# A change to a kernel

A Trainium2 kernel in Tile for eight cores. Each change is traced through the code before it is run; then its result is given, and at the end why.

## The inputs

From the reference program:

~~~python
kernel_name = 'mk_decoder_preln_d1_seqx_r8_2ab441'
~~~

The reference program's inputs, by name, type and shape, before any split over the cores:

~~~text
x: bfloat16 [4, 256, 128]
ctx_1024: bfloat16 [4, 256, 128]
L0_attn_W_qkv: bfloat16 [3072, 128]
L0_attn_b_qkv: bfloat16 [3072]
L0_attn_W_o: bfloat16 [128, 1024]
L0_attn_b_o: bfloat16 [128]
L0_xattn_Wq: bfloat16 [128, 128]
L0_xattn_bq: bfloat16 [128]
L0_xattn_Wk: bfloat16 [128, 128]
L0_xattn_bk: bfloat16 [128]
L0_xattn_Wv: bfloat16 [128, 128]
L0_xattn_bv: bfloat16 [128]
L0_xattn_Wo: bfloat16 [128, 128]
L0_xattn_bo: bfloat16 [128]
L0_ffn_Wr: bfloat16 [128, 8]
L0_ffn_br: bfloat16 [8]
L0_ffn_W1: bfloat16 [8, 128, 512]
L0_ffn_b1: bfloat16 [8, 512]
L0_ffn_W2: bfloat16 [8, 512, 128]
L0_ffn_b2: bfloat16 [8, 128]
~~~

## The kernel

This version passes the check below.

~~~python
import concourse.tile as tile, concourse.bass as bass
from concourse import mybir
from concourse.replica_groups import get_cc_xor_peer_info
BF = mybir.dt.bfloat16
F32 = mybir.dt.float32
A = mybir.ActivationFunctionType
AX = mybir.AxisListType
ALU = mybir.AluOpType
EPS_RMS = 1.1920929e-07
EPS_LN = 1e-05
ET = mybir.EngineType
I32 = mybir.dt.int32
DEN_LO, DEN_HI = 1.0e-25, 1.0e25
def input_shard_spec():
    return {
        "x": (("core_a", "core_b"), None, None),
        "ctx_1024": (("core_a", "core_b"), None, None),
        "L0_attn_W_qkv": ("hbm", None),
        "L0_attn_b_qkv": ("hbm",),
        "L0_attn_W_o": (None, "hbm"),
    }
def kernel(tc, ins, outs):
    nc = tc.nc
    out = outs[0]
    G = [list(range(8))]
    PE, DVE, ACT, POOL, SP = nc.tensor, nc.vector, nc.scalar, nc.gpsimd, nc.sync
    with tc.sbuf_pool(name="sb", bufs=1) as sb, tc.psum_pool(name="pp", bufs=7) as pp, tc.psum_pool(name="pw", bufs=1) as pw, \
            tc.manual_schedule(engines={ET.PE, ET.DVE, ET.Activation, ET.Pool, ET.SP}):
        def S(name, shape, dt=BF):
            return sb.tile(shape, dt, name=name)
        def bank():
            return pp.tile([128, 512], F32, name="bank")
        def bankb():
            return pp.tile([128, 1024], BF, name="bankb", tag="bank")
        def row(ap):
            return ap.rearrange("(o n) -> o n", o=1)
        def col(ap):
            return ap.rearrange("(p o) -> p o", o=1)
        xt = S("xt", [128, 2, 128])
        wqkv = S("wqkv", [128, 4, 3, 128])
        bq4 = S("bq4", [128, 128, 3])
        ctx = S("ctx", [128, 2, 128])
        wo = S("wo", [128, 4, 128])
        xw = {n: S("x" + n, [128, 128]) for n in ("Wk", "Wv", "Wq", "Wo")}
        xbc = {n: S("x" + n, [128, 1]) for n in ("bq", "bk", "bv")}
        xbo = S("xbo", [1, 128])
        xo = S("xo", [128, 128])
        bo = S("bo", [128, 128])
        wr = S("wr", [128, 8])
        br = S("br", [1, 8])
        b1c = S("b1c", [128, 128])
        b2 = S("b2", [8, 128])
        w1 = S("w1", [128, 8, 512])
        w2 = S("w2", [128, 8, 4, 128])
        zb = S("zb", [128, 512])
        DVE.memset(zb[:], 0.0)
        POOL.memset(bq4[:], 0.0)
        SP.dma_start(out=xt[:], in_=ins["x"][0].rearrange("(b p) d -> p b d", p=128))
        SP.dma_start(out=wqkv[:], in_=ins["L0_attn_W_qkv"].rearrange("(g p c) d -> p g c d", p=128, c=3))
        ACT.dma_start(out=bq4[0:4], in_=ins["L0_attn_b_qkv"].rearrange("(g p c) -> g p c", p=128, c=3))
        ACT.preload_act_table_set("natural_log_exp_and_others")
        ACT.dma_start(out=xbc["bk"][:], in_=col(ins["L0_xattn_bk"]))
        SP.dma_start(out=ctx[:], in_=ins["ctx_1024"][0].rearrange("(b p) d -> p b d", p=128))
        SP.dma_start(out=xw["Wk"][:], in_=ins["L0_xattn_Wk"][:, :])
        SP.dma_start(out=wo[:], in_=ins["L0_attn_W_o"].rearrange("o (g p) -> o g p", p=128))
        SP.dma_start(out=xw["Wv"][:], in_=ins["L0_xattn_Wv"][:, :])
        SP.dma_start(out=b1c[:, 0:32].rearrange("p (e c) -> p e c", c=4), in_=ins["L0_ffn_b1"].rearrange("e (p c) -> p e c", c=4))
        pid = SP.partition_id()
        SP.dma_start(out=xo[:], in_=ins["x"][0].rearrange("(p t) d -> p t d", t=2)[:, bass.ds(pid % 2, 1), :].rearrange("p t d -> p (t d)"))
        SP.dma_start(out=bo[:], in_=ins["L0_attn_b_o"][:].partition_broadcast(128))
        SP.dma_start(out=xbc["bv"][:], in_=col(ins["L0_xattn_bv"]))
        SP.dma_start(out=xbo[:], in_=row(ins["L0_xattn_bo"]))
        SP.dma_start(out=xw["Wo"][:], in_=ins["L0_xattn_Wo"][:, :])
        SP.dma_start(out=xw["Wq"][:], in_=ins["L0_xattn_Wq"][:, :])
        SP.dma_start(out=xbc["bq"][:], in_=col(ins["L0_xattn_bq"]))
        SP.dma_start(out=b2[:], in_=ins["L0_ffn_b2"][:, :])
        SP.dma_start(out=wr[:], in_=ins["L0_ffn_Wr"][:, :])
        SP.dma_start(out=br[:], in_=row(ins["L0_ffn_br"]))
        scratch = pw.tile([128, 512], F32, name="scratch")
        def warm(n, cols=512):
            for _ in range(n):
                PE.matmul(scratch[:, 0:cols], lhsT=zb[:, 0:128], rhs=zb[:, 0:cols], start=True, stop=True)
        mk0 = S("mk0", [128, 2, 256])
        DVE.memset(mk0[:], 0.0)
        epsr = S("epsr", [128, 2], F32)
        POOL.memset(epsr[:, 0:1], EPS_RMS * EPS_LN)
        POOL.memset(epsr[:, 1:2], EPS_LN)
        idf = S("idf", [128, 128], F32)
        POOL.memset(idf[:], 0.0)
        POOL.affine_select(out=idf[:], in_=idf[:], compare_op=ALU.not_equal, fill=1.0, base=0, pattern=[[-1, 128]], channel_multiplier=1)
        idb = S("idb", [128, 128])
        POOL.affine_select(out=mk0[:, :, 0:128], in_=mk0[:, :, 0:128], compare_op=ALU.is_ge, fill=-1.0e30, base=0, pattern=[[0, 2], [1, 128]], channel_multiplier=-1)
        onec = S("onec", [128, 1], F32)
        DVE.memset(onec[:], 1.0)
        ones = S("ones", [1, 128])
        DVE.memset(ones[:], 1.0)
        onesf = S("onesf", [1, 128], F32)
        DVE.memset(onesf[:], 1.0)
        V9 = S("V9", [128, 2, 16, 9])
        DVE.memset(V9[:, :, :, 8:9], 1.0)
        DVE.tensor_copy(idb[:], idf[:])
        pidv = DVE.partition_id()
        POOL.memset(b1c[:, 32:128], 0.0)
        hm = S("hm", [128, 16], F32)
        POOL.memset(hm[:], 1.0)
        POOL.affine_select(out=hm[:], in_=hm[:], compare_op=ALU.is_ge, fill=0.0, base=0, pattern=[[-8, 16]], channel_multiplier=1)
        POOL.affine_select(out=hm[:], in_=hm[:], compare_op=ALU.is_ge, fill=0.0, base=7, pattern=[[8, 16]], channel_multiplier=-1)
        hm4 = S("hm4", [128, 4], F32)
        bkf = S("bkf", [128, 1], F32)
        bqxf = S("bqxf", [128, 1], F32)
        POOL.tensor_copy(bkf[:], xbc["bk"][:])
        POOL.dma_start(out=w1[:], in_=ins["L0_ffn_W1"].rearrange("e d h -> d e h"))
        POOL.dma_start(out=w2[:], in_=ins["L0_ffn_W2"].rearrange("e (p c) d -> p e c d", c=4))
        xb = S("xb", [128, 128], F32)
        POOL.tensor_add(xb[:], xo[:], bo[:])
        def check_rows(d, name):
            n = d.shape[-1]
            c1 = S(name + "c", [128, n], F32)
            c2 = S(name + "d", [128, n], F32)
            cnt = S(name + "n", [128, 1], F32)
            DVE.tensor_scalar(c1[:], d, DEN_LO, None, op0=ALU.is_ge)
            DVE.scalar_tensor_tensor(c2[:], d, DEN_HI, c1[:], op0=ALU.is_le, op1=ALU.mult, accum_out=cnt[:])
            return cnt
        def check_sum(cnt):
            p = bank()
            PE.matmul(p[0:1, 0:1], lhsT=cnt[:], rhs=onec[:], start=True, stop=True)
            return p
        def check_flag(p, n, name):
            fl = S(name, [1, 1], I32)
            DVE.tensor_scalar(fl[:], p[0:1, 0:1], 128.0 * n - 0.5, None, op0=ALU.is_lt)
            return fl
        def load_flag(fl):
            return nc.values_load(fl[0:1, 0:1], engines=(ET.Pool, ET.Activation, ET.PE, ET.DVE), min_val=0, max_val=1,
                                  skip_runtime_bounds_check_because="the flag is the result of a comparison")
        def rstd(mv, name, rms):
            r = S(name, list(mv.shape[:-1]) + [1], F32)
            ACT.activation(r[:], mv[..., 1:2], A.Ln, bias=epsr[:, 0:1] if rms else epsr[:, 1:2], scale=(1.0 + EPS_RMS) if rms else 1.0)
            ACT.activation(r[:], r[:], A.Exp, scale=-0.5)
            return r
        warm(2)
        st = S("st", [128, 2, 6], F32)
        mv = S("mv", [128, 2, 2], F32)
        for b in range(2):
            DVE.bn_stats(st[:, b, :], xt[:, b, :])
        for b in range(2):
            DVE.bn_aggr(mv[:, b, :], st[:, b, :])
        rs = rstd(mv, "rs", True)
        nt = S("nt", [128, 2, 128])
        for b in range(2):
            DVE.tensor_scalar(nt[:, b, :], xt[:, b, :], mv[:, b, 0:1], rs[:, b, :], op0=ALU.subtract, op1=ALU.mult)
        UH = [(0, 2), (1, 3), (4, 6), (5, 7), (0, 2, 4, 6), (1, 3, 5, 7)]
        UN = [256, 256, 256, 256, 128, 128]
        St = [None] * 6
        def smask(u):
            St[u] = bank()
            rhs = mk0[:].rearrange("p a b -> p (a b)") if u < 4 else mk0[:, 0:1, 0:128].to_broadcast([128, 4, 128])
            PE.matmul(St[u][:], lhsT=idb[:], rhs=rhs, start=True, stop=False)
        WT = [S(f"WT{c}", [128, 4, 128]) for c in range(3)]
        def wtrans(c):
            p = bankb()
            for g in range(4):
                PE.transpose(p[:, g * 128 : (g + 1) * 128], wqkv[:, g, c, :], idb[:])
            return p
        def flat(t):
            return t[:].rearrange("p a b -> p (a b)")
        qkp = {}
        qkT = {(c, i): S(f"qkT{c}{i}", [128, 2, 256]) for c in range(2) for i in range(2)}
        def qkfill(c, i):
            qkp[c, i] = bank()
            PE.matmul(qkp[c, i][:], lhsT=bq4[:, :, c], rhs=idb[:, 2 * i : 2 * i + 2].unsqueeze(2).to_broadcast([128, 2, 256]), start=True, stop=False)
        def proj(c, i):
            for a in range(2):
                PE.matmul(qkp[c, i][:, a * 256 : (a + 1) * 256], lhsT=WT[c][:, 2 * i + a, :], rhs=nT[:], start=False, stop=(a == 1))
        def qkevac(eng, c, i, sl=slice(0, 256)):
            src = qkp[c, i][:].rearrange("p (a b) -> p a b", a=2)[:, :, sl]
            (ACT.copy if eng is ACT else DVE.tensor_copy)(qkT[c, i][:, :, sl], src)
        def smm(*us):
            for i in range(len(UH[us[0]])):
                for u in us:
                    h, n = UH[u][i], UN[u]
                    g, r = h // 2, slice(64 * (h % 2), 64 * (h % 2) + 64)
                    kb = 0 if u < 4 else 1
                    PE.matmul(St[u][:, i * n : (i + 1) * n], lhsT=qkT[1, g // 2][r, g % 2, kb * 128 : (kb + 1) * 128], rhs=qkT[0, g // 2][r, g % 2, kb * 128 : 256],
                              start=False, stop=(i == len(UH[u]) - 1))
        Eu = [S(f"E{u}", [128, len(UH[u]), UN[u]]) for u in range(6)]
        dens = S("dens", [128, 16], F32)
        UO = [0, 2, 4, 6, 8, 12]
        den = [dens[:, UO[u] : UO[u] + len(UH[u])] for u in range(6)]
        vs = [S(f"vs{u}", [128, len(UH[u]), 64]) for u in range(6)]
        def sexp(u, acc):
            n = UN[u]
            if acc:
                for i in range(len(UH[u])):
                    ACT.activation(Eu[u][:, i, :], St[u][:, i * n : (i + 1) * n], A.Exp, accum_out=dens[:, UO[u] + i : UO[u] + i + 1])
            else:
                ACT.activation(flat(Eu[u]), St[u][:], A.Exp)
        pv = [None, None]
        rec = S("rec", [128, 16], F32)
        def vrec(a, b):
            DVE.reciprocal(rec[:, a:b], dens[:, a:b])
        def vscale(u):
            n = len(UH[u])
            h0 = UH[u][0]
            src = pv[0 if u < 4 else 1][:].rearrange("p (h d) -> p h d", d=64)[:, h0 : h0 + 2 * n - 1 : 2, :]
            DVE.tensor_tensor(vs[u][:], src, rec[:, UO[u] : UO[u] + n].unsqueeze(2).to_broadcast([128, n, 64]), op=ALU.mult)
        smask(0)
        smask(1)
        warm(2)
        pw1 = wtrans(1)
        DVE.tensor_copy(flat(WT[1]), pw1[:, 0:512])
        pw0 = wtrans(0)
        ACT.copy(flat(WT[0]), pw0[:, 0:512])
        pT = bankb()
        for b in range(2):
            PE.transpose(pT[:, b * 128 : (b + 1) * 128], nt[:, b, :], idb[:])
        nT = S("nT", [128, 256])
        DVE.tensor_copy(nT[:], pT[:, 0:256])
        K0, K1 = slice(0, 128), slice(128, 256)
        qkfill(0, 0)
        qkfill(1, 0)
        proj(0, 0)
        proj(1, 0)
        qkevac(ACT, 0, 0)
        qkevac(DVE, 1, 0, K0)
        qkfill(0, 1)
        proj(0, 1)
        qkfill(1, 1)
        smm(0, 1)
        proj(1, 1)
        sexp(0, True)
        sexp(1, True)
        qkevac(DVE, 0, 1)
        qkevac(DVE, 1, 1, K0)
        pw2 = wtrans(2)
        smask(2)
        smask(3)
        DVE.tensor_copy(flat(WT[2]), pw2[:, 0:512])
        pc = bankb()
        for b in range(2):
            PE.transpose(pc[:, b * 128 : (b + 1) * 128], ctx[:, b, :], idb[:])
        cT = S("cT", [128, 256])
        DVE.tensor_copy(cT[:], pc[:, 0:256])
        qkevac(DVE, 1, 0, K1)
        qkevac(DVE, 1, 1, K1)
        DVE.reduce_sum(hm4[:], hm[:].rearrange("p (a j) -> p j a", j=4), axis=AX.X)
        def pvmm(kb):
            pv[kb] = bank()
            for g in range(4):
                PE.matmul(pv[kb][:, g * 128 : (g + 1) * 128], lhsT=idb[:, g : g + 1].to_broadcast([128, 128]), rhs=bq4[:, :, 2], start=(g == 0), stop=False)
            PE.matmul(pv[kb][:], lhsT=nT[:, kb * 128 : (kb + 1) * 128], rhs=flat(WT[2]), start=False, stop=True)
        smm(2, 3)
        sexp(2, True)
        sexp(3, True)
        pk = bank()
        PE.matmul(pk[:, 0:256], lhsT=xw["Wk"][:], rhs=cT[:], start=True, stop=True)
        kc = S("kc", [128, 256])
        pvmm(0)
        smask(4)
        smask(5)
        smm(4, 5)
        sexp(4, False)
        sexp(5, True)
        KX = S("KX", [128, 4, 256])
        def kx():
            for j in range(4):
                POOL.tensor_scalar(KX[:, j, :], kc[:], hm4[:, j : j + 1], None, op0=ALU.mult)
        vrec(0, 4)
        vscale(0)
        vscale(1)
        DVE.tensor_scalar(kc[:], pk[:, 0:256], bkf[:], None, op0=ALU.add)
        vrec(4, 8)
        vscale(2)
        vscale(3)
        kx()
        Wof = S("Wof", [128, 128], F32)
        wrf = S("wrf", [128, 8], F32)
        brf = S("brf", [1, 8], F32)
        b1f = S("b1f", [128, 32], F32)
        for d, t in ((b1f, b1c[:, 0:32]), (Wof, xw["Wo"][:]), (bqxf, xbc["bq"][:]), (wrf, wr[:]), (brf, br[:])):
            POOL.tensor_copy(d[:], t)
        pvmm(1)
        pwo = bankb()
        for g in range(4):
            PE.transpose(pwo[:, g * 128 : (g + 1) * 128], wo[:, g, :], idb[:])
        WoT = S("WoT", [128, 4, 128])
        ACT.copy(flat(WoT), pwo[:, 0:512])
        DVE.reduce_sum(dens[:, 8:12], Eu[4][:], axis=AX.X)
        vrec(8, 12)
        vscale(4)
        pz = [None] * 4
        def zfill(g):
            pz[g] = bank()
            PE.matmul(pz[g][:, 0:256], lhsT=zb[:, 0:128], rhs=zb[:, 0:256], start=True, stop=False)
        def zmm(h, kb):
            g = h // 2
            u = [i for i in range(6) if h in UH[i] and (i < 4) == (kb == 0)][0]
            i = UH[u].index(h)
            o = pz[g][64 * (h % 2) : 64 * (h % 2) + 64, 0:256]
            if kb == 0:
                PE.matmul(o, lhsT=vs[u][:, i, :], rhs=Eu[u][:, i, :], start=False, stop=False)
            else:
                PE.matmul(o[:, 128:256], lhsT=vs[u][:, i, :], rhs=Eu[u][:, i, :], start=False, stop=True)
        for g in range(4):
            zfill(g)
        for h in range(8):
            zmm(h, 0)
        for h in (0, 2, 4, 6):
            zmm(h, 1)
        warm(1)
        vrec(12, 16)
        vscale(5)
        for h in (1, 3, 5, 7):
            zmm(h, 1)
        cnt1 = check_rows(dens[:], "k1")
        pf1 = check_sum(cnt1)
        zT = [S(f"zT{g}", [128, 256]) for g in range(4)]
        part = S("part", [128, 2, 128], F32)
        def zevac():
            for g in range(4):
                (DVE.tensor_copy if g % 2 == 0 else ACT.copy)(zT[g][:], pz[g][:, 0:256])
        po = [None, None]
        def oproj():
            for qb in range(2):
                if po[qb] is None:
                    po[qb] = bank()
            for g in range(4):
                for qb in range(2):
                    PE.matmul(po[qb][:, 0:128], lhsT=zT[g][:, qb::2], rhs=WoT[:, g, :], start=(g == 0), stop=(g == 3))
        zevac()
        fl1 = check_flag(pf1, 16, "fl1")
        warm(1)
        oproj()
        rv1 = load_flag(fl1)
        with tc.If(rv1 > 0):
            nm1 = S("nm1", [128, 16], F32)
            for kb in range(2):
                pvmm(kb)
                for u in range(4) if kb == 0 else (4, 5):
                    n, k = UN[u], len(UH[u])
                    smask(u)
                    smm(u)
                    DVE.tensor_reduce(nm1[:, UO[u] : UO[u] + k], St[u][:].rearrange("p (h q) -> p h q", q=n), axis=AX.X, op=ALU.max, negate=True)
                    for i in range(k):
                        ACT.activation(Eu[u][:, i, :], St[u][:, i * n : (i + 1) * n], A.Exp, bias=nm1[:, UO[u] + i : UO[u] + i + 1], accum_out=dens[:, UO[u] + i : UO[u] + i + 1])
                    vrec(UO[u], UO[u] + k)
                    vscale(u)
            for g in range(4):
                zfill(g)
            for kb in range(2):
                for h in range(8):
                    zmm(h, kb)
            zevac()
            oproj()
        DVE.tensor_copy(part[:, 0, :], po[0][:, 0:128])
        ACT.copy(part[:, 1, :], po[1][:, 0:128])
        recv = S("recv", [128, 128], F32)
        with tc.collective(replica_groups=G, shared_outs=[recv[:]], sems=1, stream="pair") as cc:
            (sem,) = cc.sems
            for arm in tc.SwitchCoreId([ET.Pool], n=128):
                pi = get_cc_xor_peer_info(arm.logical, 1, node_id_4=arm.node_id_4)
                cc.remote_dma(recv[:], part[:, 1 - arm.logical % 2, :], remote_sem=sem, pid=pi.peer_pid, routing_id=pi.peer_routing_id, dma_engine_mask=pi.peer_dma_mask)
                cnt = bin(pi.peer_dma_mask).count("1")
            cc.wait_inc(sem, cnt, acquire=[recv[:]])
        pvv = bank()
        for b in range(2):
            PE.matmul(pvv[:, b * 128 : (b + 1) * 128], lhsT=cT[:, b * 128 : (b + 1) * 128], rhs=xw["Wv"][:], start=True, stop=True)
        pb1 = bankb()
        PE.transpose(pb1[:, 0:128], b1c[:], idb[:])
        b1T = S("b1T", [128, 128])
        ACT.copy(b1T[:], pb1[:, 0:128])
        ACT.copy(V9[:, :, :, 0:8], pvv[:, 0:256].rearrange("p (b h d) -> p b h d", b=2, d=8))
        pcv = bank()
        PE.matmul(pcv[:, 0:128], lhsT=xbc["bv"][:].to_broadcast([128, 128]), rhs=xw["Wo"][:], start=True, stop=False)
        PE.matmul(pcv[:, 0:128], lhsT=ones[:], rhs=xbo[:], start=False, stop=True)
        warm(6)
        x2a = S("x2a", [128, 128], F32)
        DVE.tensor_add(x2a[:], part[:, bass.ds(pidv % 2, 1), :].rearrange("p a b -> p (a b)"), xb[:])
        x2 = S("x2", [128, 128], F32)
        DVE.tensor_add(x2[:], x2a[:], recv[:])
        def layernorm(xin, name, dt, fill=None, y=None, mid=None):
            s6 = S(name + "s", [128, 6], F32)
            DVE.bn_stats(s6[:], xin[:])
            if mid:
                mid()
            m2 = S(name + "m", [128, 2], F32)
            DVE.bn_aggr(m2[:], s6[:])
            r = rstd(m2, name + "r", False)
            if fill:
                fill()
            y = y or S(name, [128, 128], dt)
            DVE.tensor_scalar(y[:], xin[:], m2[:, 0:1], r[:], op0=ALU.subtract, op1=ALU.mult)
            return y
        x2c = S("x2c", [128, 128], F32)
        n2 = layernorm(x2, "n2", BF, lambda: DVE.tensor_add(x2c[:], pcv[:, 0:128], x2[:]))
        pt2 = bankb()
        PE.transpose(pt2[:, 0:128], n2[:], idb[:])
        n2T = S("n2T", [128, 128])
        DVE.tensor_copy(n2T[:], pt2[:, 0:128])
        warm(1)
        pq2 = bank()
        PE.matmul(pq2[:, 0:128], lhsT=xw["Wq"][:], rhs=n2T[:], start=True, stop=True)
        QT = S("QT", [128, 128])
        DVE.tensor_scalar(QT[:], pq2[:, 0:128], bqxf[:], None, op0=ALU.add)
        warm(1)
        E2 = {(q, kb): S(f"E2_{q}{kb}", [128, 4, 128]) for q in range(4) for kb in range(2)}
        pO = [None, None]
        On = S("On", [128, 2, 64], F32)
        r16 = S("r16", [128, 2, 8, 1], F32)
        OT = [S(f"OT{i}", [128, 128], F32) for i in range(2)]
        def s2(hf, kb):
            ps = [bank(), bank()]
            for j in range(4):
                for qd in range(2):
                    quad = hf * 2 + qd
                    r = slice(32 * quad, 32 * quad + 32)
                    PE.matmul(ps[qd][:, j * 128 : (j + 1) * 128], lhsT=KX[r, j, kb * 128 : (kb + 1) * 128], rhs=QT[r, :], start=True, stop=True, tile_position=(32 * quad, 0))
            for qd in range(2):
                ACT.activation(flat(E2[hf * 2 + qd, kb]), ps[qd][:], A.Exp, scale=float(8.0**-0.5))
        def pv2(hf, t=None):
            pO[hf] = t or bank()
            for hh in range(8):
                for kb in range(2):
                    h = hf * 8 + hh
                    PE.matmul(pO[hf][:, hh * 9 : hh * 9 + 9], lhsT=E2[h // 4, kb][:, h % 4, :], rhs=V9[:, kb, h, :], start=(kb == 0), stop=(kb == 1))
            pOv = pO[hf][:, 0:72].rearrange("p (h d) -> p h d", d=9)
            DVE.reciprocal(r16[:, hf, :, :], pOv[:, :, 8:9])
            DVE.tensor_tensor(On[:, hf, :].rearrange("p (h d) -> p h d", d=8), pOv[:, :, 0:8], r16[:, hf, :, :].to_broadcast([128, 8, 8]), op=ALU.mult)
        def ot2(hf, t=None):
            pot = t or bank()
            r = slice(64 * hf, 64 * hf + 64)
            PE.transpose(pot[r, 0:128], On[:, hf, :], idf[:])
            DVE.tensor_copy(OT[hf][r, :], pot[r, 0:128])
        ph = [None] * 8
        def b1fill(e):
            ph[e] = bank()
            PE.matmul(ph[e][:], lhsT=b1T[:], rhs=idb[:, 4 * e : 4 * e + 4].unsqueeze(2).to_broadcast([128, 4, 128]), start=True, stop=False)
        s2(0, 0)
        s2(0, 1)
        warm(3)
        s2(1, 0)
        warm(3)
        pv2(0)
        s2(1, 1)
        warm(2)
        ot2(0)
        b1fill(0)
        pv2(1)
        px = [bank()]
        PE.matmul(px[0][:, 0:128], lhsT=OT[0][0:64, :], rhs=Wof[0:64, :], start=True, stop=False)
        cnt2 = check_rows(r16[:].rearrange("p a h o -> p (a h o)"), "k2")
        ot2(1)
        PE.matmul(px[0][:, 0:128], lhsT=OT[1][64:128, :], rhs=Wof[64:128, :], start=False, stop=True)
        pf2 = check_sum(cnt2)
        b1fill(1)
        b1fill(2)
        x3 = S("x3", [128, 128], F32)
        n3 = S("n3", [128, 128], F32)
        def ln3(k, fill=None, mid=None):
            DVE.tensor_add(x3[:], px[0][:, 0:128], x2c[:])
            layernorm(x3, "n3" + k, F32, fill, n3, mid)
        def xo2():
            b1fill(3)
            warm(3)
        rv2 = []
        fl2 = []
        ln3("a", lambda: rv2.append(load_flag(fl2[0])), lambda: fl2.append(check_flag(pf2, 16, "fl2")))
        xo2()
        with tc.If(rv2[0] > 0):
            scale = float(8.0**-0.5)
            nm2 = S("nm2", [128, 16], F32)
            Eq = S("Eq", [128, 256])
            ps, pe, px[0] = bank(), bankb(), bank()
            for h in range(16):
                r = slice(32 * (h // 4), 32 * (h // 4) + 32)
                PE.matmul(ps[:, 0:256], lhsT=QT[r, :], rhs=KX[r, h % 4, :], start=True, stop=True, tile_position=(32 * (h // 4), 0))
                DVE.tensor_reduce(nm2[:, h : h + 1], ps[:, 0:256], axis=AX.X, op=ALU.max, negate=True)
                DVE.tensor_scalar(nm2[:, h : h + 1], nm2[:, h : h + 1], scale, None, op0=ALU.mult)
                ACT.activation(Eq[:], ps[:, 0:256], A.Exp, bias=nm2[:, h : h + 1], scale=scale)
                for kb in range(2):
                    PE.transpose(pe[:, kb * 128 : (kb + 1) * 128], Eq[:, kb * 128 : (kb + 1) * 128], idb[:])
                for kb in range(2):
                    DVE.tensor_copy(E2[h // 4, kb][:, h % 4, :], pe[:, kb * 128 : (kb + 1) * 128])
            for hf in range(2):
                pv2(hf, ps)
                ot2(hf, ps)
                PE.matmul(px[0][:, 0:128], lhsT=OT[hf][64 * hf : 64 * hf + 64, :], rhs=Wof[64 * hf : 64 * hf + 64, :], start=(hf == 0), stop=(hf == 1))
            ln3("b")
        pt3 = bank()
        PE.transpose(pt3[:, 0:128], n3[:], idf[:])
        n3T = S("n3T", [128, 128])
        ACT.copy(n3T[:], pt3[:, 0:128])
        n3Tf = S("n3Tf", [128, 128], F32)
        DVE.tensor_copy(n3Tf[:], pt3[:, 0:128])
        H = [S(f"H{e}", [128, 512]) for e in range(8)]
        def up(e):
            fill = ph[e] is not None
            if not fill:
                ph[e] = bank()
            for c in range(4):
                PE.matmul(ph[e][:, c * 128 : (c + 1) * 128], lhsT=w1[:, e, c::4], rhs=n3T[:], start=not fill, stop=(not fill or c == 3))
        def relu_act(e):
            ACT.activation(H[e][:], ph[e][:], A.Relu)
        def relu_dve(e):
            DVE.tensor_scalar(H[e][:], ph[e][:], 0.0, None, op0=ALU.max)
        def relu_dve4(e):
            for c in range(4):
                DVE.tensor_scalar(H[e][:, c * 128 : (c + 1) * 128], ph[e][:, c * 128 : (c + 1) * 128], b1f[:, 4 * e + c : 4 * e + c + 1], 0.0, op0=ALU.add, op1=ALU.max)
        def relu_act4(e):
            for c in range(4):
                ACT.activation(H[e][:, c * 128 : (c + 1) * 128], ph[e][:, c * 128 : (c + 1) * 128], A.Relu, bias=b1f[:, 4 * e + c : 4 * e + c + 1])
        wn = S("wn", [128, 8], F32)
        fin = S("fin", [128, 128])
        yo = {}
        def down(e):
            yo[e] = bank()
            for c in range(4):
                PE.matmul(yo[e][:, 0:128], lhsT=H[e][:, c * 128 : (c + 1) * 128], rhs=w2[:, e, c, :], start=(c == 0), stop=(c == 3))
        def acc(e, prev, name):
            o = S(name, [128, 128], F32) if name else fin
            if prev is None:
                DVE.tensor_scalar(o[:], yo[e][:, 0:128], wn[:, e : e + 1], None, op0=ALU.mult)
            else:
                DVE.scalar_tensor_tensor(o[:], yo[e][:, 0:128], wn[:, e : e + 1], prev[:], op0=ALU.mult, op1=ALU.add)
            return o
        up(0)
        relu_act(0)
        psc = bank()
        PE.matmul(psc[:, 0:8], lhsT=onesf[:], rhs=brf[:], start=True, stop=False)
        PE.matmul(psc[:, 0:8], lhsT=n3Tf[:], rhs=wrf[:], start=False, stop=True)
        up(1)
        sc = S("sc", [128, 8], F32)
        DVE.tensor_copy(sc[:], psc[:, 0:8])
        top = S("top", [128, 8], F32)
        DVE.max(top[:], sc[:])
        ml = S("ml", [128, 1], F32)
        DVE.tensor_scalar(ml[:], top[:, 0:1], -1.0, None, op0=ALU.mult)
        relu_dve(1)
        ex = S("ex", [128, 8], F32)
        ACT.activation(ex[:], sc[:], A.Exp, bias=ml[:])
        up(2)
        relu_act(2)
        wgt = S("wgt", [128, 8], F32)
        ssm = S("ssm", [128, 1], F32)
        DVE.scalar_tensor_tensor(wgt[:], sc[:], top[:, 1:2], ex[:], op0=ALU.is_ge, op1=ALU.mult, accum_out=ssm[:])
        rsm = S("rsm", [128, 1], F32)
        DVE.reciprocal(rsm[:], ssm[:])
        DVE.tensor_scalar(wn[:], wgt[:], rsm[:], None, op0=ALU.mult)
        up(3)
        relu_act(3)
        up(4)
        down(0)
        a = acc(0, x3, "a0")
        relu_dve4(4)
        up(5)
        relu_act4(5)
        down(1)
        b = acc(1, None, "a1")
        pwt = bank()
        PE.transpose(pwt[0:8, 0:128], wn[:], idf[:])
        wnT = S("wnT", [8, 128])
        ACT.copy(wnT[:], pwt[0:8, 0:128])
        down(2)
        a = acc(2, a, "a2")
        b1fill(6)
        up(6)
        relu_act(6)
        down(3)
        b = acc(3, b, "a3")
        b1fill(7)
        up(7)
        relu_act(7)
        pb2 = bank()
        PE.matmul(pb2[:, 0:128], lhsT=wnT[:], rhs=b2[:], start=True, stop=True)
        down(4)
        a = acc(4, a, "a4")
        bb = S("ab", [128, 128], F32)
        DVE.tensor_add(bb[:], pb2[:, 0:128], b[:])
        down(5)
        a = acc(5, a, "a5")
        down(6)
        b = acc(6, bb, "a6")
        ab = S("abm", [128, 128], F32)
        DVE.tensor_add(ab[:], a[:], b[:])
        down(7)
        acc(7, ab, None)
        every = S("every", [128, 8, 128])
        with tc.collective(replica_groups=G, shared_outs=[every[:]], sems=1) as cc:
            (sem,) = cc.sems
            inc = cc.remote_dma_broadcast_einops(every[:], fin[:], remote_sem=sem, repeat="R p f -> S p R f")
            cc.wait_inc(sem, inc, acquire=[every[:]])
        SP.dma_start(out=out.rearrange("a (p t) d -> p a (t d)", t=2), in_=every[:].rearrange("p (a t) d -> p a (t d)", t=2))
~~~

## The check

Each version is built for the chip and then run in the instruction-level simulator with its race detector on. The run must end, and the outputs must be finite and agree with the reference within bounds. A version can fail by a data race, a semaphore race, a deadlock, NaN or inf, wrong values, a read of memory that it has not written, or a refusal by the build. The simulator fills memory that was never written with NaN and refuses most reads of bytes that still belong to an earlier tile. Tile gives a tile its slot at its first write; tiles of one tag take their slots in the order in which the code first writes them, while other ready work may be reordered; a deadlock over slots is found when the kernel is built.

## Change 1, to the kernel above

~~~diff
--- before.py
+++ after.py
@@ -113,12 +113,14 @@
         POOL.dma_start(out=w2[:], in_=ins["L0_ffn_W2"].rearrange("e (p c) d -> p e c d", c=4))
         xb = S("xb", [128, 128], F32)
         POOL.tensor_add(xb[:], xo[:], bo[:])
-        def check_rows(d, name):
+        def check_rows(d, name, mid=None):
             n = d.shape[-1]
             c1 = S(name + "c", [128, n], F32)
             c2 = S(name + "d", [128, n], F32)
             cnt = S(name + "n", [128, 1], F32)
             DVE.tensor_scalar(c1[:], d, DEN_LO, None, op0=ALU.is_ge)
+            if mid:
+                mid()
             DVE.scalar_tensor_tensor(c2[:], d, DEN_HI, c1[:], op0=ALU.is_le, op1=ALU.mult, accum_out=cnt[:])
             return cnt
         def check_sum(cnt):
@@ -153,6 +155,9 @@
         St = [None] * 6
         def smask(u):
             St[u] = bank()
+            if u in (2, 3):
+                PE.matmul(St[u][:].rearrange("p (a b) -> p a b", a=2)[:, :, 0:128], lhsT=idb[:], rhs=mk0[:, :, 0:128], start=True, stop=False)
+                return
             rhs = mk0[:].rearrange("p a b -> p (a b)") if u < 4 else mk0[:, 0:1, 0:128].to_broadcast([128, 4, 128])
             PE.matmul(St[u][:], lhsT=idb[:], rhs=rhs, start=True, stop=False)
         WT = [S(f"WT{c}", [128, 4, 128]) for c in range(3)]
@@ -180,8 +185,10 @@
                     h, n = UH[u][i], UN[u]
                     g, r = h // 2, slice(64 * (h % 2), 64 * (h % 2) + 64)
                     kb = 0 if u < 4 else 1
-                    PE.matmul(St[u][:, i * n : (i + 1) * n], lhsT=qkT[1, g // 2][r, g % 2, kb * 128 : (kb + 1) * 128], rhs=qkT[0, g // 2][r, g % 2, kb * 128 : 256],
-                              start=False, stop=(i == len(UH[u]) - 1))
+                    lhsT = qkT[1, g // 2][r, g % 2, kb * 128 : (kb + 1) * 128]
+                    for a, b in ((0, 128), (128, 256)) if u in (2, 3) else ((0, n),):
+                        PE.matmul(St[u][:, i * n + a : i * n + b], lhsT=lhsT, rhs=qkT[0, g // 2][r, g % 2, kb * 128 + a : kb * 128 + b],
+                                  start=(a > 0), stop=(a > 0 or i == len(UH[u]) - 1))
         Eu = [S(f"E{u}", [128, len(UH[u]), UN[u]]) for u in range(6)]
         dens = S("dens", [128, 16], F32)
         UO = [0, 2, 4, 6, 8, 12]
@@ -276,8 +283,6 @@
         wrf = S("wrf", [128, 8], F32)
         brf = S("brf", [1, 8], F32)
         b1f = S("b1f", [128, 32], F32)
-        for d, t in ((b1f, b1c[:, 0:32]), (Wof, xw["Wo"][:]), (bqxf, xbc["bq"][:]), (wrf, wr[:]), (brf, br[:])):
-            POOL.tensor_copy(d[:], t)
         pvmm(1)
         pwo = bankb()
         for g in range(4):
@@ -306,13 +311,13 @@
             zmm(h, 0)
         for h in (0, 2, 4, 6):
             zmm(h, 1)
-        warm(1)
         vrec(12, 16)
-        vscale(5)
-        for h in (1, 3, 5, 7):
+        cnt1 = check_rows(dens[:], "k1", lambda: vscale(5))
+        for h in (1, 3):
             zmm(h, 1)
-        cnt1 = check_rows(dens[:], "k1")
         pf1 = check_sum(cnt1)
+        for h in (5, 7):
+            zmm(h, 1)
         zT = [S(f"zT{g}", [128, 256]) for g in range(4)]
         part = S("part", [128, 2, 128], F32)
         def zevac():
@@ -326,11 +331,10 @@
             for g in range(4):
                 for qb in range(2):
                     PE.matmul(po[qb][:, 0:128], lhsT=zT[g][:, qb::2], rhs=WoT[:, g, :], start=(g == 0), stop=(g == 3))
+        fl1 = check_flag(pf1, 16, "fl1")
         zevac()
-        fl1 = check_flag(pf1, 16, "fl1")
-        warm(1)
+        rv1 = load_flag(fl1)
         oproj()
-        rv1 = load_flag(fl1)
         with tc.If(rv1 > 0):
             nm1 = S("nm1", [128, 16], F32)
             for kb in range(2):
@@ -369,6 +373,8 @@
         b1T = S("b1T", [128, 128])
         ACT.copy(b1T[:], pb1[:, 0:128])
         ACT.copy(V9[:, :, :, 0:8], pvv[:, 0:256].rearrange("p (b h d) -> p b h d", b=2, d=8))
+        for d, t in ((bqxf, xbc["bq"][:]), (Wof, xw["Wo"][:]), (wrf, wr[:]), (brf, br[:]), (b1f, b1c[:, 0:32])):
+            ACT.copy(d[:], t)
         pcv = bank()
         PE.matmul(pcv[:, 0:128], lhsT=xbc["bv"][:].to_broadcast([128, 128]), rhs=xw["Wo"][:], start=True, stop=False)
         PE.matmul(pcv[:, 0:128], lhsT=ones[:], rhs=xbo[:], start=False, stop=True)
@@ -406,7 +412,7 @@
         pO = [None, None]
         On = S("On", [128, 2, 64], F32)
         r16 = S("r16", [128, 2, 8, 1], F32)
-        OT = [S(f"OT{i}", [128, 128], F32) for i in range(2)]
+        OT = S("OT", [128, 128], F32)
         def s2(hf, kb):
             ps = [bank(), bank()]
             for j in range(4):
@@ -425,11 +431,11 @@
             pOv = pO[hf][:, 0:72].rearrange("p (h d) -> p h d", d=9)
             DVE.reciprocal(r16[:, hf, :, :], pOv[:, :, 8:9])
             DVE.tensor_tensor(On[:, hf, :].rearrange("p (h d) -> p h d", d=8), pOv[:, :, 0:8], r16[:, hf, :, :].to_broadcast([128, 8, 8]), op=ALU.mult)
-        def ot2(hf, t=None):
+        def wo2(p, t=None):
             pot = t or bank()
-            r = slice(64 * hf, 64 * hf + 64)
-            PE.transpose(pot[r, 0:128], On[:, hf, :], idf[:])
-            DVE.tensor_copy(OT[hf][r, :], pot[r, 0:128])
+            PE.transpose(pot[:, 0:128], On[:].rearrange("p a b -> p (a b)"), idf[:])
+            DVE.tensor_copy(OT[:], pot[:, 0:128])
+            PE.matmul(p[:, 0:128], lhsT=OT[:], rhs=Wof[:], start=True, stop=True)
         ph = [None] * 8
         def b1fill(e):
             ph[e] = bank()
@@ -442,25 +448,22 @@
         pv2(0)
         s2(1, 1)
         warm(2)
-        ot2(0)
         b1fill(0)
         pv2(1)
         px = [bank()]
-        PE.matmul(px[0][:, 0:128], lhsT=OT[0][0:64, :], rhs=Wof[0:64, :], start=True, stop=False)
         cnt2 = check_rows(r16[:].rearrange("p a h o -> p (a h o)"), "k2")
-        ot2(1)
-        PE.matmul(px[0][:, 0:128], lhsT=OT[1][64:128, :], rhs=Wof[64:128, :], start=False, stop=True)
+        wo2(px[0])
         pf2 = check_sum(cnt2)
-        b1fill(1)
-        b1fill(2)
+        for e in range(1, 4):
+            b1fill(e)
         x3 = S("x3", [128, 128], F32)
         n3 = S("n3", [128, 128], F32)
         def ln3(k, fill=None, mid=None):
             DVE.tensor_add(x3[:], px[0][:, 0:128], x2c[:])
             layernorm(x3, "n3" + k, F32, fill, n3, mid)
         def xo2():
-            b1fill(3)
-            warm(3)
+            b1fill(4)
+            warm(2)
         rv2 = []
         fl2 = []
         ln3("a", lambda: rv2.append(load_flag(fl2[0])), lambda: fl2.append(check_flag(pf2, 16, "fl2")))
@@ -482,8 +485,7 @@
                     DVE.tensor_copy(E2[h // 4, kb][:, h % 4, :], pe[:, kb * 128 : (kb + 1) * 128])
             for hf in range(2):
                 pv2(hf, ps)
-                ot2(hf, ps)
-                PE.matmul(px[0][:, 0:128], lhsT=OT[hf][64 * hf : 64 * hf + 64, :], rhs=Wof[64 * hf : 64 * hf + 64, :], start=(hf == 0), stop=(hf == 1))
+            wo2(px[0], ps)
             ln3("b")
         pt3 = bank()
         PE.transpose(pt3[:, 0:128], n3[:], idf[:])
@@ -524,65 +526,63 @@
             return o
         up(0)
         relu_act(0)
-        psc = bank()
-        PE.matmul(psc[:, 0:8], lhsT=onesf[:], rhs=brf[:], start=True, stop=False)
-        PE.matmul(psc[:, 0:8], lhsT=n3Tf[:], rhs=wrf[:], start=False, stop=True)
+        psc, pwt, pb2 = scratch[:, 0:8], scratch[0:8, 128:256], scratch[:, 256:384]
+        PE.matmul(psc, lhsT=onesf[:], rhs=brf[:], start=True, stop=False)
+        PE.matmul(psc, lhsT=n3Tf[:], rhs=wrf[:], start=False, stop=True)
+        sc = S("sc", [128, 8], F32)
+        DVE.tensor_copy(sc[:], psc)
         up(1)
-        sc = S("sc", [128, 8], F32)
-        DVE.tensor_copy(sc[:], psc[:, 0:8])
+        relu_act(1)
+        up(2)
         top = S("top", [128, 8], F32)
         DVE.max(top[:], sc[:])
         ml = S("ml", [128, 1], F32)
         DVE.tensor_scalar(ml[:], top[:, 0:1], -1.0, None, op0=ALU.mult)
-        relu_dve(1)
         ex = S("ex", [128, 8], F32)
         ACT.activation(ex[:], sc[:], A.Exp, bias=ml[:])
-        up(2)
         relu_act(2)
+        up(3)
+        relu_act(3)
+        up(4)
         wgt = S("wgt", [128, 8], F32)
         ssm = S("ssm", [128, 1], F32)
         DVE.scalar_tensor_tensor(wgt[:], sc[:], top[:, 1:2], ex[:], op0=ALU.is_ge, op1=ALU.mult, accum_out=ssm[:])
+        relu_dve(4)
         rsm = S("rsm", [128, 1], F32)
         DVE.reciprocal(rsm[:], ssm[:])
         DVE.tensor_scalar(wn[:], wgt[:], rsm[:], None, op0=ALU.mult)
-        up(3)
-        relu_act(3)
-        up(4)
         down(0)
         a = acc(0, x3, "a0")
-        relu_dve4(4)
         up(5)
         relu_act4(5)
         down(1)
         b = acc(1, None, "a1")
-        pwt = bank()
-        PE.transpose(pwt[0:8, 0:128], wn[:], idf[:])
-        wnT = S("wnT", [8, 128])
-        ACT.copy(wnT[:], pwt[0:8, 0:128])
-        down(2)
-        a = acc(2, a, "a2")
         b1fill(6)
         up(6)
         relu_act(6)
-        down(3)
-        b = acc(3, b, "a3")
+        down(2)
+        a = acc(2, a, "a2")
         b1fill(7)
         up(7)
         relu_act(7)
-        pb2 = bank()
-        PE.matmul(pb2[:, 0:128], lhsT=wnT[:], rhs=b2[:], start=True, stop=True)
+        wnT = S("wnT", [8, 128])
+        PE.transpose(pwt, wn[:], idf[:])
+        DVE.tensor_copy(wnT[:], pwt)
+        down(3)
+        b = acc(3, b, "a3")
         down(4)
+        PE.matmul(pb2, lhsT=wnT[:], rhs=b2[:], start=True, stop=True)
         a = acc(4, a, "a4")
         bb = S("ab", [128, 128], F32)
-        DVE.tensor_add(bb[:], pb2[:, 0:128], b[:])
+        DVE.tensor_add(bb[:], pb2, b[:])
+        ab = S("abm", [128, 128], F32)
+        DVE.tensor_add(ab[:], a[:], bb[:])
         down(5)
-        a = acc(5, a, "a5")
+        a = acc(5, ab, "a5")
         down(6)
-        b = acc(6, bb, "a6")
-        ab = S("abm", [128, 128], F32)
-        DVE.tensor_add(ab[:], a[:], b[:])
+        a = acc(6, a, "a6")
         down(7)
-        acc(7, ab, None)
+        acc(7, a, None)
         every = S("every", [128, 8, 128])
         with tc.collective(replica_groups=G, shared_outs=[every[:]], sems=1) as cc:
             (sem,) = cc.sems
~~~

### Trace

1. The hunks, in order.
 - `check_rows` gains a `mid` call between its two DVE operations.
 - `smask(u)` for u in (2, 3) fills only columns 0:128 and 256:384 of the bank with the mask, `start=True`.
 - `smm` for u in (2, 3) splits each head's 256 columns into two matmuls, with `start=(a > 0)`.
 - The five POOL copies into `b1f`, `Wof`, `bqxf`, `wrf`, `brf` become ACT copies after the `V9` copy.
 - `warm(1)` goes twice. `vscale(5)` runs inside `check_rows`, `pf1` is issued before heads 5 and 7, and `fl1` and `rv1` move earlier.
 - `OT` is one tile, and `wo2` replaces `ot2` plus two half-K matmuls.
 - `b1fill(4)` is added and one warm matmul is dropped.
 - `psc`, `pwt`, `pb2` become slices of `scratch`. The MoE tail and its sum are reordered.

2. `check_rows(dens[:], "k1", lambda: vscale(5))`: does `vscale(5)` have its reciprocals? `vrec(12, 16)` is traced before it and writes `rec[:, 12:16]`. `dens[:, 12:16]` comes from `sexp(5, True)` and `dens[:, 8:12]` from the `reduce_sum`. `c1` is written before `c2` reads it. The two calls only interleave, so this closes.

3. `pf1` is issued while `pz[2]` and `pz[3]` are open. It takes its own bank, so its `start=True` cannot clear a `pz` bank. The four `pz` tiles and `pf1` make five, and `pv[1]`, last read by `vscale(5)`, makes six of seven. `rv1` is loaded before `oproj()`, but `oproj()` is still traced before the `If`, so `po[0]` and `po[1]` are written either way.

4. `ACT.copy(d[:], t)` now writes the five constants. Their sources are DMA-loaded tiles, and all operands are in SBUF. First readers: `bqxf` in `QT`, `Wof` in `wo2`, `brf` and `wrf` in `psc`, `b1f` in `relu_act4(5)`. All are traced later, and the semaphores follow from the tile accesses. Closed.

5. `smask(2)` writes through `St[u][:].rearrange(... a=2)[:, :, 0:128]`, which is columns 0:128 and 256:384. The right side, `mk0[:, :, 0:128]`, is the triangular block twice and matches in shape. Columns 128:256 and 384:512 are unwritten. Does anything read them first? `smm` writes both with `start=True` before `sexp`, so no unwritten read results.

6. What do those starts do to the rest of the bank? For u=2, `UH[2]` is (4, 6) and n is 256. The bank's life is:
 - mask: start; bits set on 0:128 and 256:384.
 - i=0, a=0 (head 4): columns 0:128, start False; bits set, so scores add onto the mask.
 - i=0, a=128: columns 128:256, `start=(a > 0)` True.
 - i=1, a=0 (head 6): columns 256:384, start False.
 - i=1, a=128: columns 384:512, start True.
 
 The Trainium skill's page "PSUM — Partial Sum Buffer" says a starting matmul clears the written bits over the whole 2 KiB bank in every quadrant it writes, leaving the data. `St[2]` is [128, 512] F32, exactly one bank, and each output has 128 partitions, so all four quadrants are cleared. After the third line the bits for 256:384 are clear. The fourth line therefore overwrites rather than adds, and the -1.0e30 entries are gone for head 6.

7. Does the interleaving in `smm(2, 3)` rescue this? The loop alternates u inside each i, but `St[3]` is another bank and runs the same sequence for heads 5 and 7. Matmuls complete in program order, so head 7 loses its mask likewise. Units 0 and 1 take the single `((0, n),)` range with start False and keep theirs. Units 4 and 5 do as well.

8. Consequence on a chip: `sexp(2, True)` takes the exponential of unmasked scores in columns 256:384. `dens` for heads 6 and 7 then sums over forbidden queries too: for key 127 it is 256 terms instead of 129. `zmm` multiplies by those `Eu` entries, so queries before a key receive its value, and `vs` for those heads is scaled wrongly for later queries also. On a chip everything stays finite, and `DEN_LO`/`DEN_HI` do not notice a denominator that is merely larger. The recovery branch would use the same `smm` anyway.

9. Slots in the second `If`: `ph[0..4]` are now held across it, five of seven. `ps` and `pe` bring it to seven. Does the new `px[0]` need an eighth? It is first written in `wo2(px[0], ps)`, after the last read of `pe` at h=15, so it can take that slot. The first `If` already needs such releases within the branch: `po` two, `pv[0]` and `St[0..3]` fill seven before `pvmm(1)`. No cycle appears.

10. Before that `If`: `ph[0]`, `pot`, `px[0]`, `pf2`, `ph[1..3]` fill seven. `ph[4]` waits for a release, and `pot` is freed by the `OT` copy, which must precede the already issued `px[0]` matmul. That closes.

11. `wo2`: `On` flattened is column 64*hf + 8*h + d, so the transpose puts half 0 in rows 0:64 and half 1 in 64:128, as `Wof` expects. In the branch, `pot` is `ps`; both `pv2` calls have been read out by DVE first.

12. `scratch` slices: `psc` is read into `sc` before the transpose into `pwt`, `pwt` is read into `wnT` before `pb2` consumes it, and `pb2` starts with `start=True`. The accesses share one tile, so Tile orders PE against DVE on that bank. The last `warm` precedes them.

13. The tail: a0, a2, a4 go into `a`; a1, a3 and `pb2` go into `bb`; `ab` joins them; then 5, 6 and 7 are added. Each expert counts once. `up(4)` finds `ph[4]` filled and `relu_dve(4)` adds no second bias, while expert 5 gets `b1f`. Consistent.

14. Weighing: no race, slot cycle or missing write was found. On a chip the bits cleared by the `a=128` start are certain on every schedule and remove the causal mask from two of eight heads on the executed path. A doubt is whether their share of the final output stays within the bounds. With leaked keys and altered denominators feeding the projection, the norms and a top-2 router, the forecast is a finite mismatch.

Verdict before the run: it gives wrong values (chance of passing: 9 in 100).

### Result

The version deadlocked.

~~~text
concourse.bass_interp.DeadlockException: Deadlock detected!
Tile bank_874 (needed by I-871, BassTileConditionalBlock from kernel.py::471) is waiting for a slot of tag 'bank' (without tag= or offset=, a tile's tag is its name) of pool 'pp' (bufs=7); only 5 of that tag's slots are held (by bank_809, bank_842, bank_844, bank_846, bank_867), but this control-flow block can't start until as many are free as its body uses.
If the tiles on a line above must be live at the same time, raise bufs= for their tag or give some of them another tag.
Core 0, ins I-1054, InstMatmult from kernel.py::491 deadlocked waiting for instruction I-1052, InstTensorScalarPtr from kernel.py::397 to complete in instruction I-1054
Core 0, ins I-1054, InstMatmult from kernel.py::491 deadlocked waiting for instruction I-871, BassTileConditionalBlock from kernel.py::471 to start in instruction I-1054
Core 0, ins I-1054, InstMatmult from kernel.py::491 deadlocked waiting for instruction I-1043, InstMatmult from kernel.py::438 to start in instruction I-1054
Core 0, ins I-1056, InstTensorCopy from kernel.py::493 deadlocked waiting for instruction I-1054, InstMatmult from kernel.py::491 to complete in instruction I-1056
Core 0, ins I-1056, InstTensorCopy from kernel.py::493 deadlocked waiting for instruction I-871, BassTileConditionalBlock from kernel.py::471 to start in instruction I-1056
Core 0, ins I-1056, InstTensorCopy from kernel.py::493 deadlocked waiting for instruction I-1043, InstMatmult from kernel.py::438 to start in instruction I-1056
Core 0, ins I-1058, InstTensorCopy from kernel.py::495 deadlocked waiting for instruction I-1056, InstTensorCopy from kernel.py::493 to complete in instruction I-1058
Core 0, ins I-1058, InstTensorCopy from kernel.py::495 deadlocked waiting for instruction I-871, BassTileConditionalBlock from kernel.py::471 to start in instruction I-1058
[cut]
~~~

## Trying a fix

The message puts the block at kernel.py::471, the second `tc.If`, short of a slot for bank_874 (likely `ps`). Five of seven are held: recounted, `ph[0]` to `ph[4]`. Two are free, but the body has three bank tiles, `ps`, `pe`, `px[0]`, and must find its slots before starting; the expert relus that release the fills come after it. Step 9 counted on reuse inside the body. The added `b1fill(4)` set this off: the passing kernel held four. The later lines, cut at the end, wait on the block. A repair must leave three slots; filling `ph[4]` behind the block keeps the prefill. Step 6's finding also stands: `start=(a > 0)` clears the mask's bits for heads 6 and 7, so those starts must go.

~~~diff
--- before.py
+++ after.py
@@ -189,5 +189,5 @@
                     for a, b in ((0, 128), (128, 256)) if u in (2, 3) else ((0, n),):
                         PE.matmul(St[u][:, i * n + a : i * n + b], lhsT=lhsT, rhs=qkT[0, g // 2][r, g % 2, kb * 128 + a : kb * 128 + b],
-                                  start=(a > 0), stop=(a > 0 or i == len(UH[u]) - 1))
+                                  start=False, stop=(i == len(UH[u]) - 1 and b == n))
         Eu = [S(f"E{u}", [128, len(UH[u]), UN[u]]) for u in range(6)]
         dens = S("dens", [128, 16], F32)
@@ -463,5 +463,4 @@
             layernorm(x3, "n3" + k, F32, fill, n3, mid)
         def xo2():
-            b1fill(4)
             warm(2)
         rv2 = []
@@ -488,4 +487,5 @@
             wo2(px[0], ps)
             ln3("b")
+        b1fill(4)
         pt3 = bank()
         PE.transpose(pt3[:, 0:128], n3[:], idf[:])
~~~

Four fills across the block leave three slots, as in the passing kernel. Behind it, five fills and `pt3` make six of seven, and the relus release them. The mask's start clears the bank and sets bits only on its columns, so non-starting scores add there and overwrite elsewhere, as `pvmm` already does across columns. The remaining risk is a fault in the reordered tail or `scratch` slices that the deadlock hid; steps 12 and 13 show none, so a pass is likely. Chance of passing: 88 in 100.

The patched version passed the check.

The run confirms that the two mends together pass the check; neither was run alone, nor was the patched version run on a chip. The patch cures the slot shortage and keeps `ph[4]` prefilled, but gives up its fill ahead of the second `tc.If`. "A repair must leave three slots" is too strong: a body using fewer `bank` tiles could also do, for instance with `ps` in the idle `scratch`.

## Why change 1 failed

The deciding rule comes from the message: a control-flow block "can't start until as many are free as its body uses". Reuse of a slot inside the body does not excuse a short start. The required number is not printed. It exceeds two and is likely three. It cannot be the plain total of tiles, because the first `If` writes fourteen in a pool of seven. Before the change, `b1fill(3)` was the last fill ahead of the block, so only `ph[0]` to `ph[3]` were held across it and `ph[4]` was not in the count.

The second fault has its own rule, from the Trainium skill's PSUM page: a start clears the written bits of the whole bank in the quadrants it writes. With `start=False`, a score is added where the mask set the bit and overwrites where the mask's start left it clear. Before the change only the mask's matmul started each `St` bank, so nothing later could clear its bits.

On a chip. The build stops while the instructions are being ordered, so no program exists and nothing reaches a chip.

The trace in hindsight. Step 9 went wrong. It counted correctly, "five of seven. `ps` and `pe` bring it to seven", then let `px[0]` take the slot of `pe` inside the body, without checking what Tile demands at the block's entry. The first `If` was poor support: only `po[0]` and `po[1]` need stay held across it, so five slots can be free at its start.

The mask fault of steps 6 to 8 is real in the printed code. The build stopped first, so its effect on the values was not run. Step 14 repeated that there was no slot cycle, and ranked the mask fault first although a build refusal precedes any value. The patched version mends both, so its pass does not measure what the mask fault alone would have done.

To carry over. When a change keeps one more pool tile live across a `tc.If`, count the slots free at the block's start against the tiles of that tag its body uses, and do not count on reuse inside the body to make up a shortage. A total above the free slots is a warning and not proof, since the first `If` writes fourteen such tiles and builds.
